# Two adaLN layers: latent attention, routed experts, Toeplitz token mixing, gated feed-forward

A Trainium2 kernel in raw Bass, and a series of changes to it. Each change is traced through the code, then its result is given.

The kernel runs eight phases in the order of `PHASES`, and each phase opens an `nc.Block()` with one instruction stream for each engine that it uses. The tensor engine multiplies and transposes into the eight banks of `g.ps`, the scalar and vector engines evacuate them into SBUF buffers, gpsimd clears buffers, and the sync engine issues most of the DMAs. Inside a phase, hand-written semaphores order the streams: in the loops most thresholds are worked out from the loop variable, such as `2 * it + k + 1` in a `Fori` loop over chunks of 512 tokens. `phase_setup` and `phase_project` allocate their semaphores with `nc.alloc_semaphore` and end with a clear and an all-engine barrier, while the later phases take scoped ones from `nc.semaphore`. The token rows stay in `g.x`, and queries, keys, values and routing weights pass through DRAM tensors such as `g.d_qh` and `g.d_wt`.

## The inputs

The reference program's inputs, by name, type and shape:

~~~text
L0_attn_x: float32 [2, 2048, 256]
L0_attn_W_kv_down: float32 [256, 128]
L0_attn_W_k_up: float32 [128, 256]
L0_attn_W_v_up: float32 [128, 256]
L0_attn_W_q: float32 [256, 256]
L0_attn_W_q_rope: float32 [256, 32]
L0_attn_W_k_rope: float32 [128, 32]
L0_attn_W_o: float32 [256, 256]
L0_ffn_gate_w: float32 [256, 8]
L0_ffn_gate_b: float32 [8]
L0_ffn_w1: float32 [8, 256, 256]
L0_ffn_b1: float32 [8, 256]
L0_ffn_w2: float32 [8, 256, 256]
L0_ffn_b2: float32 [8, 256]
L0_ffn_w3: float32 [8, 256, 256]
L0_ffn_b3: float32 [8, 256]
L0_c: float32 [2, 256]
L0_wmod: float32 [256, 1536]
L1_attn_W_A: float32 [16, 256]
L1_attn_W_V: float32 [256, 256]
L1_attn_W_O: float32 [256, 256]
L1_attn_b_O: float32 [256]
L1_ffn_W_r: float32 [256, 256]
L1_ffn_W_k: float32 [256, 256]
L1_ffn_W_v: float32 [256, 256]
L1_ffn_mu_r: float32 [256]
L1_ffn_mu_k: float32 [256]
L1_c: float32 [2, 256]
L1_wmod: float32 [256, 1536]
~~~

## The kernel

This version passes the check below. Parts that the changes do not touch are left out, as marked.

~~~python
from contextlib import ExitStack
from types import SimpleNamespace
import numpy as np
import concourse.bass as bass
from concourse import mybir
ALU = mybir.AluOpType
ACT = mybir.ActivationFunctionType
AX = mybir.AxisListType
F32 = mybir.dt.float32
F16 = mybir.dt.float16
BF16 = mybir.dt.bfloat16
P = 128
NB = 2
T = 2048
C = 256
KT = C // P
CH = 512
TPC = CH // P
NCH = T // CH
NT = T // P
NH, HD, DR, DC = 16, 16, 32, 128
HG = 4
NG = NH // HG
E = 8
EPS = 1e-5
INV_SCALE = 1.0 / float(np.sqrt(HD + DR))
NEG = -1.0e30
SHIFT_UNIT = 64.0
SA, CA, GA, SB, CB, GB = range(6)
# ... lines 30 to 32 left out
    def at(self, base):
        self.base, self.n = base, 0
# ... lines 35 to 62 left out
LN_LINKS = 2
def phase_setup(nc, g):
    with ExitStack() as c:
        def sb(n, s, d=F32):
            return c.enter_context(nc.sbuf_tensor("su_" + n, s, d))
        sems = []
        def sem(n):
            sems.append(nc.alloc_semaphore(n))
            return sems[-1]
        wmod = sb("wmod", [P, 2, KT, 6 * C])
        cT = sb("cT", [P, 2, KT, NB])
        ec = sb("ec", [P, 2, KT, NB])
# ... lines 75 to 80 left out
        bo1 = sb("bo1", [1, C])
        wv1 = sb("wv1", [P, KT, C])
        msk32 = sb("msk32", [P, 2, P])
        s_x = sem("su_x")
        s_ld = sem("su_loads")
        s_exp = sem("su_exp")
        s_silu = sem("su_silu")
        s_mod = sem("su_mod")
        s_gate = sem("su_gate")
        s_gate_free = sem("su_gate_free")
        s_chain = sem("su_chain")
        ps = g.ps
        NLD = 9
        block = c.enter_context(nc.Block())
        @block.sync
        def _(sp):
            sp.dma_start(cT[:, :, :, :], g.i_cT).then_inc(s_ld, 16)
            sp.dma_start(wmod[:, 0], g.i_wmod0.rearrange("(k p) n -> p k n", p=P)).then_inc(s_ld, 16)
            sp.dma_start(g.x[:, 0:NT, :], g.i_x[0:T, :].rearrange("(t p) c -> p t c", p=P)).then_inc(s_x, 16)
            sp.dma_start(g.x[:, NT:, :], g.i_x[T:, :].rearrange("(t p) c -> p t c", p=P)).then_inc(s_x, 16)
            sp.dma_start(g.ident[:, :], g.i_ident).then_inc(s_ld, 16)
            sp.dma_start(msk32[:, :, :], g.i_mask).then_inc(s_ld, 16)
            sp.wait_ge(s_x, 32)
        @block.scalar
        def _(act):
            act.dma_start(wmod[:, 1], g.i_wmod1.rearrange("(k p) n -> p k n", p=P)).then_inc(s_ld, 16)
            act.dma_start(wo0[:, :, :], g.i_wo0.rearrange("g p n -> p g n")).then_inc(s_ld, 16)
            act.dma_start(wo1[:, :, :], g.i_wo1.rearrange("(k p) n -> p k n", p=P)).then_inc(s_ld, 16)
            act.dma_start(bo1[:, :], g.i_bo1).then_inc(s_ld, 16)
            act.dma_start(wv1[:, :, :], g.i_wv1.rearrange("(k p) n -> p k n", p=P)).then_inc(s_ld, 16)
            act.wait_ge(s_ld, 16 * NLD)
            act.activation(ec[:, :, :, :], cT[:, :, :, :], ACT.Exp, scale=-1.0).then_inc(s_exp, 1)
        @block.vector
        def _(dve):
# ... lines 115 to 148 left out
        def _(pe):
            pe.wait_ge(s_silu, 1)
            for l in range(2):
                for j, chunk in enumerate((SA, CA, SB, CB)):
                    for k in range(KT):
                        o = ((l * 4 + j) * KT + k) * NB
                        for kk in range(KT):
                            w0 = chunk * C + k * P
                            ins = pe.matmul(ps[:, 0, o:o + NB], wmod[:, l, kk, w0:w0 + P], sc[:, l, kk, :],
                                            start=(kk == 0), stop=(kk == KT - 1))
            ins.then_inc(s_mod, 1)
            for l in range(2):
                for b in range(NB):
                    for j, chunk in enumerate((GA, GB)):
                        for kk in range(KT):
                            ins = pe.matmul(ps[:, 1 + l * NB + b, j * C:(j + 1) * C],
                                            sc[:, l, kk, b:b + 1].to_broadcast([P, P]),
                                            wmod[:, l, kk, chunk * C:(chunk + 1) * C],
                                            start=(kk == 0), stop=(kk == KT - 1))
                    ins.then_inc(s_gate, 1)
    nc.clear_and_free_semaphores(sems)
    nc.all_engine_barrier()
def phase_project(nc, g):
    with ExitStack() as c:
        def sb(n, s, d=F32):
            return c.enter_context(nc.sbuf_tensor("pj_" + n, s, d))
        sems = []
        def sem(n):
            sems.append(nc.alloc_semaphore("pj_" + n))
            return sems[-1]
        ps = g.ps
        wkv = sb("wkv", [P, KT, DC])
        wq = sb("wq", [P, KT, C])
# ... lines 182 to 203 left out
        NBANK = 6
# ... lines 205 to 211 left out
        NST = 11
        OUTS = ["ckv", "q0", "q1", "qr", "kr", "k0", "k1", "v0", "v1"]
        NO = len(OUTS)
# ... lines 215 to 219 left out
        block = c.enter_context(nc.Block())
        @block.gpsimd
        def _(pool):
            pool.memset(g.bq[:, :, :], 0.0).then_inc(init_done, 1)
            pool.memset(g.bk[:, :, :], 0.0).then_inc(init_done, 1)
            pool.memset(va[:, :, :, :, HD:32], 1.0).then_inc(init_done, 1)
        @block.sync
        def _(sp):
            for dst, src in ((wkv[:, :, :], g.i_wkv.rearrange("(k p) n -> p k n", p=P)),
                             (wq[:, :, :], g.i_wq.rearrange("(k p) n -> p k n", p=P)),
                             (wqr[:, :, :], g.i_wqr.rearrange("(k p) n -> p k n", p=P)),
                             (wkr[:, :], g.i_wkr), (wku[:, :], g.i_wku), (wvu[:, :], g.i_wvu),
                             (cs[:, :], g.i_cs)):
                sp.dma_start(dst, src).then_inc(w_ld, 16)
            with sp.Fori(0, NCH) as it:
                for b in range(NB):
                    cols = bass.ds(b * T + it * CH, CH)
                    sp.wait_ge(rope_ready[b], 2 * it + 2)
                    sp.dma_start(g.d_qrh[:, cols], roth[0:32, b, 0, :]).then_inc(stored[b], 16)
                    sp.dma_start(g.d_krh[:, cols], roth[0:32, b, 1, :]).then_inc(stored[b], 16)
                    sp.wait_ge(hi_ready[b], 4 * it + 4)
                    sp.wait_ge(lo_ready[b], 4 * it + 4)
                    for n, (dh, dl) in enumerate(((g.d_qh, g.d_ql), (g.d_kh, g.d_kl))):
                        for k in range(KT):
                            sp.dma_start(dh[k * P:(k + 1) * P, cols], hi[:, b, n, k, :]).then_inc(stored[b], 16)
                            sp.dma_start(dl[k * P:(k + 1) * P, cols], lo[:, b, n, k, :]).then_inc(stored[b], 16)
                    sp.wait_ge(va_ready[b], 2 * it + 2)
                    sp.dma_start(g.d_va[:, bass.ds(b * NT + it * TPC, TPC), :],
                                 va[:, b].rearrange("p t h d -> p t (h d)")).then_inc(stored[b], 16)
            for b in range(NB):
                sp.wait_ge(stored[b], 16 * NST * NCH)
        @block.vector
        def _(dve):
            ch = Chain(dve, chain_s)
            links = LN_LINKS + 2 * 3
            dve.wait_ge(w_ld, 16 * 7)
            dve.wait_ge(init_done, 3)
            with dve.Fori(0, NCH) as it:
                for b in range(NB):
                    ch.at((it * NB + b) * links)
                    dve.wait_ge(tr_done[b], 2 * it)
                    ln_rows(dve, ch, g.x, b * NT + it * TPC, hn[:, b], ln, b, it).then_inc(hn_ready[b], 1)
                    dve.wait_ge(stored[b], 16 * NST * it)
                    cols = bass.ds(it * CH, CH)
                    def low(name, n, k, i):
# ... lines 265 to 285 left out
                    low("k1", 1, 1, 3)
        @block.scalar
        def _(act):
            act.wait_ge(init_done, 3)
            with act.Fori(0, NCH) as it:
                for b in range(NB):
                    ln_root(act, ln, g.eps, b, it)
                    for k in range(KT):
                        act.wait_ge(tr_done[b], 2 * it + k + 1)
                        act.activation(ht[:, b, k, :], ps[:, k, :], ACT.Identity, scale=g.mod[:, 0, 1, k, b:b + 1],
                                       bias=g.mod[:, 0, 0, k, b:b + 1]).then_inc(ht_ready[b], 1)
                    def ready(name):
                        bk, _, o = slot(b, name)
                        act.wait_ge(out_ready, it * NB * NO + o + 1)
                        return ps[:, 2 + bk, :]
                    act.activation(ckv[:, b, :], ready("ckv"), ACT.Copy).then_inc(ckv_ready[b], 1)
                    act.wait_ge(stored[b], 16 * NST * it)
                    act.activation(hi[:, b, 0, 0, :], ready("q0"), ACT.Copy).then_inc(hi_ready[b], 1)
                    act.activation(hi[:, b, 0, 1, :], ready("q1"), ACT.Copy).then_inc(hi_ready[b], 1)
                    act.activation(hi[:, b, 1, 0, :], ready("k0"), ACT.Copy).then_inc(hi_ready[b], 1)
                    act.activation(hi[:, b, 1, 1, :], ready("k1"), ACT.Copy).then_inc(hi_ready[b], 1)
                    for j, name in enumerate(("v0", "v1")):
                        act.activation(va[:, b, 2 * j:2 * j + 2, :, 0:HD].rearrange("p t h d -> p (t h) d"),
                                       ready(name).rearrange("p (n d) -> p n d", d=HD),
                                       ACT.Copy).then_inc(va_ready[b], 1)
        @block.tensor
        def _(pe):
            pe.wait_ge(w_ld, 16 * 7)
            with pe.Fori(0, NCH) as it:
                for b in range(NB):
# ... lines 316 to 325 left out
                    def readers(bk, turn):
# ... lines 327 to 340 left out
                        return [(va_ready[bb], 2 * i - (name == "v0") if not back else 2 * i)]
                    pe.wait_ge(ht_ready[b], 2 * it + 2)
                    def product(name, pairs):
                        freed(name)
# ... lines 345 to 362 left out
                            ins = pe.matmul(ps[:, 2 + bk, t * C:(t + 1) * C], ckv[:, b, tok:tok + P], wvu[:, :],
                                            start=True, stop=True)
                        ins.then_inc(out_ready, 1)
    nc.clear_and_free_semaphores(sems)
    nc.all_engine_barrier()
def attn_steps():
    return [(qc, kb) for qc in reversed(range(NCH)) for kb in range(TPC * (qc + 1))]
def max_items():
    return [(h, qb, j) for qb in range(NT) for h in range(HG) for j in range(qb // TPC + 1)]
def phase_attention(nc, g):
    STEPS, ITEMS = attn_steps(), max_items()
    NS, NI = len(STEPS), len(ITEMS)
    M0, MPER = 4, 5
    M_END = M0 + (NI + MPER - 1) // MPER
# ... lines 377 to 382 left out
    SLOTS = max(w_slot) + 1
    W_USES = 2 * NCH
    USES = W_USES + 1
    w_use = {s: sum(1 for r in w_slot if r < s) + (1 if M_END + 1 < s else 0) for s in w_slot}
    m_use = sum(1 for r in w_slot if r <= M_END + 1)
    with ExitStack() as c:
        def sb(n, s, d=F32):
            return c.enter_context(nc.sbuf_tensor("at_" + n, s, d))
        def sem(n):
            return c.enter_context(nc.semaphore("at_" + n))
# ... lines 393 to 406 left out
        once = sem("once")
        ld = [sem(f"ld{b}") for b in range(NB)]
        shift_ld = [sem(f"shift_ld{b}") for b in range(NB)]
        mx_ready, mx_done = sem("mx_ready"), sem("mx_done")
        mm_init, mm_ready, mt_ready = sem("mm_init"), sem("mm_ready"), sem("mt_ready")
        small_free = sem("small_free")
        sc_ready = [sem(f"sc_ready{f}") for f in range(2)]
# ... lines 414 to 416 left out
        O, SMALL, MAXB = 4, 5, 6
        NLD = 7
        masks = g.maskb
        block = c.enter_context(nc.Block())
        def units(eng, body):
# ... lines 422 to 425 left out
            body(NG - 1, 1, True)
        def index(grp, b):
            return grp * NB + b
        @block.gpsimd
        def _(pool):
            pool.memset(sq[:, :, :, :], 0.0).then_inc(init_q, 1)
            pool.memset(sk[0:96, :, :, :], 0.0).then_inc(init_k, 1)
            pool.wait_ge(init_k, 1)
            pool.memset(sk[96:P, :, :, :], SHIFT_UNIT).then_inc(init_k, 1)
        @block.sync
        def _(sp):
            sp.wait_ge(init_q, 1)
            sp.wait_ge(init_k, 2)
            for b in range(NB):
                for h in range(HG):
                    sp.dma_start(sq[16:48, b, h, :], g.d_qrh[:, b * T:(b + 1) * T]).then_inc(once, 16)
                    sp.dma_start(sk[16:48, b, h, :], g.d_krh[:, b * T:(b + 1) * T]).then_inc(once, 16)
            def load(grp, b):
                rows = bass.ds(grp * (HG * HD), HG * HD)
                cols = slice(b * T, (b + 1) * T)
                def heads(d):
                    return d[rows, cols].rearrange("(h d) n -> d h n", d=HD)
                if not (isinstance(grp, int) and grp == 0):
                    sp.wait_ge(pv_done[(NS - 1) % 2], (index(grp - 1, b) + 1) * (NS // 2))
                for dst, src in ((sq[0:16, b], g.d_qh), (sk[0:16, b], g.d_kh), (sq[48:64, b], g.d_ql),
                                 (sk[48:64, b], g.d_kh), (sq[64:80, b], g.d_qh), (sk[64:80, b], g.d_kl)):
                    sp.dma_start(dst, heads(src)).then_inc(ld[b], 16)
                sp.dma_start(vl[:, b], g.d_va[:, b * NT:(b + 1) * NT, bass.ds(grp * (HG * 32), HG * 32)])\
                  .then_inc(ld[b], 16)
            def shift(grp, b, use):
                sp.wait_ge(small_free, use)
                sp.dma_start(sq[P - 1:P, b].rearrange("p h (t q) -> p (h t) q", q=P), mr[:, b, :])\
                  .then_inc(shift_ld[b], 16)
            load(0, 0)
            load(0, 1)
            shift(0, 0, 1)
            def after(grp, b):
                return index(grp, b) * USES + 1 + m_use + 1
            with sp.Fori(0, NG - 1) as grp:
                shift(grp, 1, after(grp, 0))
                load(grp + 1, 0)
                shift(grp + 1, 0, after(grp, 1))
                load(grp + 1, 1)
            shift(NG - 1, 1, after(NG - 1, 0))
        @block.tensor
        def _(pe):
            def maxima(v, grp, b, i):
                h, qb, j = ITEMS[i]
                lo, hi_ = j * CH, min(j * CH + CH, (qb + 1) * P)
# ... lines 475 to 550 left out
        def _(act):
            def body(grp, b, last):
                u = index(grp, b)
                for n, (qc, kb) in enumerate(STEPS):
                    off = max(kb - TPC * qc, 0) * P
                    act.wait_ge(pv_done[n % 2], u * (NS // 2) + n // 2)
                    for f in range(2):
                        act.wait_ge(sc_ready[f], u * NS + n + 1)
                        act.activation(pr[:, n % 2, f, :, off:CH], ps[:, 2 * f:2 * f + 2, off:CH], ACT.Exp,
                                       scale=INV_SCALE).then_inc(exp_done[f], 1)
            units(act, body)
# ... lines 562 to 615 left out
def phase_route(nc, g):
    with ExitStack() as c:
        def sb(n, s, d=F32):
            return c.enter_context(nc.sbuf_tensor("ro_" + n, s, d))
        def sem(n):
            return c.enter_context(nc.semaphore("ro_" + n))
# ... lines 622 to 647 left out
        def _(sp):
            sp.dma_start(gw[:, :, :], g.i_gw.rearrange("(k p) e -> p k e", p=P)).then_inc(w_ld, 16)
            sp.dma_start(gbias[:, :], g.i_gb).then_inc(w_ld, 16)
            sp.dma_start(before[:, :, :], g.i_before).then_inc(w_ld, 16)
            sp.wait_ge(wt_ready, 1)
            sp.dma_start(g.d_wt, wt[:, :, :].rearrange("e b n -> e (b n)")).then_inc(stored, 16)
            sp.wait_ge(stored, 16)
# ... lines 655 to 687 left out
        def _(act):
            act.wait_ge(w_ld, 48)
            with act.Fori(0, NCH) as it:
                for b in range(NB):
                    cols = bass.ds(b * T + it * CH, CH)
                    ln_root(act, ln, g.eps, b, it)
                    for k in range(KT):
                        act.wait_ge(tr_done[b], 2 * it + k + 1)
                        act.activation(g.ht[:, k, cols], ps[:, k, :], ACT.Identity, scale=g.mod[:, 0, 3, k, b:b + 1],
                                       bias=g.mod[:, 0, 2, k, b:b + 1]).then_inc(ht_ready[b], 1)
                    act.wait_ge(gate_done[b], it + 1)
                    act.activation(lg[:, b, bass.ds(it * CH, CH)], ps[0:E, 2 + b, :], ACT.Identity,
                                   bias=gbias[:, 0:1]).then_inc(lg_ready[b], 1)
            for b in range(NB):
                act.wait_ge(nmax_ready, b + 1)
                act.activation(lg[:, b, :], lg[:, b, :], ACT.Exp, bias=nmax[:, b:b + 1],
                               accum_out=gsum[:, b:b + 1]).then_inc(soft_ready, 1)
            for n in range(NB * NCH):
                act.wait_ge(it_done, n + 1)
                act.activation(g.chosen[:, n // NCH, (n % NCH) * CH:(n % NCH + 1) * CH], ps[0:E, 1 + n % 4, :],
                               ACT.Copy).then_inc(it_ready, 1)
# ... lines 709 to 738 left out
def phase_experts(nc, g):
    with ExitStack() as c:
        def sb(n, s, d=F32):
            return c.enter_context(nc.sbuf_tensor("ex_" + n, s, d))
        def sem(n):
            return c.enter_context(nc.semaphore("ex_" + n))
# ... lines 745 to 748 left out
        h1 = sb("h1", [P, 2, KT, CH])
        h2 = sb("h2", [P, 2, KT, CH])
        h3 = sb("h3", [P, 2, KT, CH])
        vacc = sb("vacc", [P, 2, KT, NB * NCH])
        vt = sb("vt", [P, E, KT])
        vtk = sb("vtk", [P, KT, E])
        vg = sb("vg", [E, NB, C])
        NC_ = NB * NCH
        NBODY = 2 * NC_
# ... lines 758 to 765 left out
        SEQ = [(l, s - l) for s in range(NBODY + 2) for l in range(3) if 0 <= s - l < NBODY]
        PAIR = {key: n % 4 for n, key in enumerate(SEQ)}
        NLD = 5
        block = c.enter_context(nc.Block())
        @block.sync
        def _(sp):
            with sp.Fori(0, E // 2) as it:
                for p in range(2):
                    e = it * 2 + p
                    sp.wait_ge(vt_done[p], it)
                    for l, src in enumerate((g.i_w1, g.i_w2, g.i_w3)):
                        sp.dma_start(w[:, p, l], src[bass.ds(e, 1)].rearrange("e (k p) o -> p (e k) o", p=P))\
                          .then_inc(ld[p], 16)
                    sp.dma_start(bias[:, p], g.i_b[bass.ds(e, 1)].rearrange("e p l k -> p (e l) k"))\
                      .then_inc(ld[p], 16)
                    sp.dma_start(wb[:, p, :], g.d_wt[bass.ds(e, 1), :].to_broadcast([P, NB * T])).then_inc(ld[p], 16)
        @block.tensor
        def _(pe):
            with pe.Fori(0, E // 2) as it:
                for n, (l, cc) in enumerate(SEQ):
                    p, chunk = cc // NC_, cc % NC_
                    if l == 0 and chunk == 0:
                        pe.wait_ge(ld[p], (it + 1) * (16 * NLD))
                    left = [0 if n == 0 else None] * 3
                    if n >= 4:
                        left[SEQ[n - 4][0]] = SEQ[n - 4][1] + 1
                    if l:
                        left[l - 1] = max(left[l - 1] or 0, cc + 1)
                    for m in range(3):
                        if left[m] is None:
                            continue
                        if m < 2:
                            pe.wait_ge(act_h[m], it * NBODY + left[m])
                            pe.wait_ge(dve_h[m], it * NBODY + left[m])
                        else:
                            pe.wait_ge(dve_y, it * NBODY + left[m])
                    src = (g.ht[:, :, chunk * CH:(chunk + 1) * CH], h1[:, cc % 2], h2[:, cc % 2])[l]
                    for o in range(KT):
                        for k in range(KT):
                            ins = pe.matmul(ps[:, 2 * PAIR[l, cc] + o, :], w[:, p, l, k, o * P:(o + 1) * P], src[:, k, :],
                                            start=(k == 0), stop=(k == KT - 1))
                    ins.then_inc(ready[l], 1)
            pe.wait_ge(v_ready, 1)
            for k in range(KT):
                ins = pe.transpose(ps[0:E, 0, k * P:(k + 1) * P], vtk[:, k, :], g.ident[:, :])
            ins.then_inc(v_tr, 1)
            for n in range(NB * NT // 2):
                b = n // (NT // 2)
                pe.wait_ge(v_ready, 2 + b)
                if n >= 4:
                    pe.wait_ge(x_done, n - 3)
# ... lines 817 to 822 left out
        def _(act):
            with act.Fori(0, E // 2) as it:
                for s in range(NBODY + 3):
                    for l, h in ((0, h1), (1, h2)):
                        cc = s - l
                        if 0 <= cc < NBODY:
                            act.wait_ge(ready[l], it * NBODY + cc + 1)
                            act.activation(h[:, cc % 2, 0, :], ps[:, 2 * PAIR[l, cc], :], ACT.Relu,
                                           bias=bias[:, cc // NC_, l, 0:1]).then_inc(act_h[l], 1)
                    cc = s - 3
                    if 0 <= cc < NBODY:
                        p = cc // NC_
                        if cc % NC_ == 0:
                            act.wait_ge(vt_done[p], it)
                        act.wait_ge(dve_y, it * NBODY + cc + 1)
                        for o in range(KT):
                            ins = act.activation(h3[:, cc % 2, o, :], h3[:, cc % 2, o, :], ACT.Relu,
                                                 accum_out=vacc[:, p, o, cc % NC_:cc % NC_ + 1])
                        ins.then_inc(act_v, 1)
        @block.vector
        def _(dve):
            ch = Chain(dve, chain_s)
            with dve.Fori(0, E // 2) as it:
                for s in range(NBODY + 4):
                    for l, h in ((0, h1), (1, h2)):
                        cc = s - l
                        if 0 <= cc < NBODY:
                            dve.wait_ge(ready[l], it * NBODY + cc + 1)
                            dve.tensor_scalar(h[:, cc % 2, 1, :], ps[:, 2 * PAIR[l, cc] + 1, :],
                                              bias[:, cc // NC_, l, 1:2], 0.0, ALU.add, ALU.max).then_inc(dve_h[l], 1)
                    cc = s - 2
                    if 0 <= cc < NBODY:
                        p, chunk = cc // NC_, cc % NC_
                        dve.wait_ge(ready[2], it * NBODY + cc + 1)
                        dve.wait_ge(act_v, it * NBODY + max(cc - 1, 0))
                        for o in range(KT):
                            ins = dve.scalar_tensor_tensor(h3[:, cc % 2, o, :], ps[:, 2 * PAIR[2, cc] + o, :],
                                                           bias[:, p, 2, o:o + 1], wb[:, p, chunk * CH:(chunk + 1) * CH],
                                                           ALU.add, ALU.mult)
                        ins.then_inc(dve_y, 1)
                    cc = s - 4
                    if 0 <= cc < NBODY and cc % NC_ == NC_ - 1:
                        p = cc // NC_
                        dve.wait_ge(act_v, it * NBODY + cc + 1)
                        dve.tensor_reduce(vt[:, bass.ds(it * 2 + p, 1), :].rearrange("p e k -> p (e k)"),
                                          vacc[:, p], AX.X, ALU.add).then_inc(vt_done[p], 1)
            dve.wait_ge(vt_done[1], E // 2)
            dve.tensor_copy(vtk[:, :, :], vt[:, :, :].rearrange("p e k -> p k e")).then_inc(v_ready, 1)
            dve.wait_ge(v_tr, 1)
            for b in range(NB):
                dve.tensor_tensor(vg[:, b, :], ps[0:E, 0, 0:C], g.gb0[:, b, :], ALU.mult).then_inc(v_ready, 1)
            for n in range(NB * NT // 2):
                dve.wait_ge(o_ready, n + 1)
# ... lines 876 to 878 left out
def phase_mix(nc, g):
    with ExitStack() as c:
        def sb(n, s, d=F32):
            return c.enter_context(nc.sbuf_tensor("mi_" + n, s, d))
        def sem(n):
            return c.enter_context(nc.semaphore("mi_" + n))
# ... lines 885 to 910 left out
        @block.gpsimd
        def _(pool):
            pool.memset(zero[:, :, :], 0.0).then_inc(zn_ready, 1)
        @block.sync
        def _(sp):
            sp.dma_start(wa[:, :, :], g.i_wa.rearrange("(k p) h -> p k h", p=P)).then_inc(w_ld, 16)
            sp.dma_start(wv[:, :, :], g.i_wv.rearrange("(k p) n -> p k n", p=P)).then_inc(w_ld, 16)
            sp.wait_ge(zn_ready, 1 + NB)
            sp.dma_start(g.d_z[:, :, 0:P], zero[:, :, :]).then_inc(zstored, 16)
            sp.dma_start(g.d_z[:, :, P:], z[:, :, :]).then_inc(zstored, 16)
            sp.wait_ge(zstored, 32)
            with sp.Fori(0, NH // 2) as it:
                for p in range(2):
                    for b in range(NB):
                        sp.wait_ge(mix_done[p][b], it)
                        row = g.d_z[bass.ds(it * 2 + p, 1), b, 1:1 + T]
                        src = bass.AP(row.tensor, row.offset, [[1, P], [1, T]])
                        sp.dma_start(tz[:, p, b, :], src).then_inc(toep_ld[p][b], 16)
        @block.vector
        def _(dve):
            ch = Chain(dve, chain_s)
            with dve.Fori(0, NCH) as it:
                for b in range(NB):
                    ch.at((it * NB + b) * LN_LINKS)
                    dve.wait_ge(tr_done[b], 2 * it)
                    ln_rows(dve, ch, g.x, b * NT + it * TPC, hn[:, b], ln, b, it).then_inc(hn_ready[b], 1)
                    for j in range(2):
                        dve.wait_ge(v_done[b], 2 * it + j + 1)
                        dve.tensor_copy(vn[:, bass.ds(b * NT + it * TPC + 2 * j, 2), :],
                                        ps[:, 4 + 2 * b + j, :].rearrange("p (t c) -> p t c", t=2)).then_inc(v_ready[b], 1)
            ch.at(NCH * NB * LN_LINKS)
            for b in range(NB):
                dve.wait_ge(z_ready[b], NCH)
                ins = dve.tensor_reduce(nmax[:, b:b + 1], z[:, b, :], AX.X, ALU.max, negate=True)
                ins.then_inc(nmax_ready, 1)
            dve.wait_ge(exp_ready, NB)
            ch.link(dve.reciprocal(zrec[:, :], zsum[:, :]))
            for b in range(NB):
                dve.tensor_scalar(z[:, b, :], z[:, b, :], zrec[:, b:b + 1], None, ALU.mult).then_inc(zn_ready, 1)
            with dve.Fori(0, NH // 2) as it:
                for p in range(2):
                    for b in range(NB):
                        dve.wait_ge(mix_done[p][b], it + 1)
                        dve.tensor_copy(g.mixed[:, b * NT:(b + 1) * NT, bass.ds((it * 2 + p) * HD, HD)],
                                        ps[:, 2 * p + b, 0:C].rearrange("p (t d) -> p t d", d=HD))\
                           .then_inc(mix_read[p][b], 1)
        @block.scalar
        def _(act):
            with act.Fori(0, NCH) as it:
                for b in range(NB):
                    ln_root(act, ln, g.eps, b, it)
                    for k in range(KT):
                        act.wait_ge(tr_done[b], 2 * it + k + 1)
                        act.activation(backwards(ht[:, b, k, :]), ps[:, k, :].rearrange("p (t n) -> p t n", n=P),
                                       ACT.Identity, scale=g.mod[:, 1, 1, k, b:b + 1],
                                       bias=g.mod[:, 1, 0, k, b:b + 1]).then_inc(ht_ready[b], 1)
                    act.wait_ge(z_done[b], it + 1)
                    act.activation(z[:, b, bass.ds(it * CH, CH)].rearrange("h (t n) -> h t n", n=P),
                                   backwards(ps[0:NH, 2 + b, :]), ACT.Copy,
                                   scale=float(HD) ** -0.5).then_inc(z_ready[b], 1)
            for b in range(NB):
                act.wait_ge(nmax_ready, b + 1)
                act.activation(z[:, b, :], z[:, b, :], ACT.Exp, bias=nmax[:, b:b + 1],
                               accum_out=zsum[:, b:b + 1]).then_inc(exp_ready, 1)
        @block.tensor
        def _(pe):
            pe.wait_ge(w_ld, 32)
            with pe.Fori(0, NCH) as it:
                for b in range(NB):
                    pe.wait_ge(hn_ready[b], it + 1)
                    for k in range(KT):
                        pe.wait_ge(ht_ready[1 - b], 2 * it + 2 * b)
                        for t in range(TPC):
                            ins = pe.transpose(ps[:, k, t * P:(t + 1) * P], hn[:, b, t, k * P:(k + 1) * P], g.ident[:, :])
                        ins.then_inc(tr_done[b], 1)
                    pe.wait_ge(ht_ready[b], 2 * it + 2)
                    pe.wait_ge(z_ready[b], it)
                    for k in range(KT):
                        ins = pe.matmul(ps[0:NH, 2 + b, :], wa[:, k, :], ht[:, b, k, :], start=(k == 0), stop=(k == KT - 1))
                    ins.then_inc(z_done[b], 1)
                    for j in range(2):
                        pe.wait_ge(v_ready[b], 2 * it + j)
                        for t in range(2):
                            tok = (2 * j + t) * P
                            for k in range(KT):
                                ins = pe.matmul(ps[:, 4 + 2 * b + j, t * C:(t + 1) * C], ht[:, b, k, tok:tok + P],
                                                wv[:, k, :], start=(k == 0), stop=(k == KT - 1))
                        ins.then_inc(v_done[b], 1)
            for b in range(NB):
                pe.wait_ge(v_ready[b], 2 * NCH)
            with pe.Fori(0, NH // 2) as it:
                for p in range(2):
                    for b in range(NB):
                        pe.wait_ge(toep_ld[p][b], (it + 1) * 16)
                        pe.wait_ge(mix_read[p][b], it)
                        for d in range(NT):
                            ins = pe.matmul(ps[:, 2 * p + b, d * HD:C], tz[:, p, b, d * P:(d + 1) * P],
                                            vn[:, b * NT:(b + 1) * NT - d, bass.ds((it * 2 + p) * HD, HD)],
                                            start=(d == 0), stop=(d == NT - 1))
                        ins.then_inc(mix_done[p][b], 1)
def phase_mix_out(nc, g):
    with ExitStack() as c:
        def sem(n):
            return c.enter_context(nc.semaphore("mo_" + n))
        ps = g.ps
        at = c.enter_context(nc.sbuf_tensor("mo_at", [P, 2, KT, CH], F32))
        st = c.enter_context(nc.sbuf_tensor("mo_st", [P, NB * NT, 6], F32))
        sd = c.enter_context(nc.sbuf_tensor("mo_sd", [P, NB * NT], F32))
        tr_done, at_ready, o_ready, x_done = sem("tr_done"), sem("at_ready"), sem("o_ready"), sem("x_done")
        st_done, var_ready, root_ready = sem("st_done"), sem("var_ready"), sem("root_ready")
        N = NB * NCH
        block = c.enter_context(nc.Block())
        @block.tensor
        def _(pe):
            def turn(n):
                for k in range(KT):
                    if n:
                        pe.wait_ge(at_ready, KT * (n - 1) + k + 1)
                    for t in range(TPC):
                        ins = pe.transpose(ps[:, k, t * P:(t + 1) * P], g.mixed[:, n * TPC + t, k * P:(k + 1) * P],
                                           g.ident[:, :])
                    ins.then_inc(tr_done, 1)
            turn(0)
            for n in range(N):
                b = n // NCH
                if n + 1 < N:
                    turn(n + 1)
                pe.wait_ge(at_ready, KT * (n + 1))
                for j in range(2):
                    m = 2 * n + j
                    if m >= 4:
                        pe.wait_ge(x_done, m - 3)
                    for t in range(2):
                        tok = (2 * j + t) * P
                        out = ps[:, 2 + m % 4, t * C:(t + 1) * C]
                        for k in range(KT):
                            pe.matmul(out, at[:, n % 2, k, tok:tok + P], g.wo1g[:, b, k, :], start=(k == 0), stop=False)
                        ins = pe.matmul(out, g.ones1[:, :], g.bo1g[:, b, :], start=False, stop=True)
                    ins.then_inc(o_ready, 1)
        @block.scalar
        def _(act):
            for n in range(N):
                if n >= 2:
                    act.wait_ge(o_ready, 2 * (n - 1))
                for k in range(KT):
                    act.wait_ge(tr_done, KT * n + k + 1)
                    act.activation(at[:, n % 2, k, :], ps[:, k, :], ACT.Copy).then_inc(at_ready, 1)
            act.wait_ge(var_ready, 1)
            act.activation(sd[:, :], g.mv[:, :, 1], ACT.Sqrt, bias=g.eps[:, 0:1]).then_inc(root_ready, 1)
        @block.vector
        def _(dve):
            for m in range(2 * N):
                dve.wait_ge(o_ready, m + 1)
                xs = g.x[:, 2 * m:2 * m + 2, :]
                dve.tensor_tensor(xs, xs, ps[:, 2 + m % 4, :].rearrange("p (t c) -> p t c", t=2), ALU.add)\
                   .then_inc(x_done, 1)
                dve.wait_ge(x_done, m + 1)
                for t in range(2 * m, 2 * m + 2):
                    ins = dve.bn_stats(st[:, t, :], g.x[:, t, :])
            ins.then_inc(st_done, 1)
            dve.wait_ge(st_done, 1)
            for t in range(NB * NT):
                ins = dve.bn_aggr(g.mv[:, t, :], st[:, t, :])
            ins.then_inc(var_ready, 1)
            dve.wait_ge(root_ready, 1)
            dve.reciprocal(g.rs[:, :], sd[:, :])
def phase_ffn(nc, g):
    with ExitStack() as c:
        def sb(n, s, d=F32):
            return c.enter_context(nc.sbuf_tensor("ff_" + n, s, d))
        def sem(n):
            return c.enter_context(nc.semaphore("ff_" + n))
# ... lines 1083 to 1110 left out
        def _(pool):
            pool.memset(ht[:, :, :, CH:CH + 1], 0.0).then_inc(zero_done, 1)
            with pool.Fori(0, NCH) as it:
                for b in range(NB):
                    pool.wait_ge(v_done[b], 2 * it)
                    for k in range(KT):
                        pool.wait_ge(kr_ready[b], 2 * it + k + 1)
                        pool.tensor_tensor(ka[:, b, k, :], kr[:, b, k, :], kr[:, b, k, :], ALU.mult)\
                            .then_inc(ka_ready[b], 1)
        @block.sync
        def _(sp):
            sp.dma_start(wr[:, :, :], g.i_wr.rearrange("(k p) n -> p k n", p=P)).then_inc(w_ld, 16)
            sp.dma_start(wk[:, :, :], g.i_wk.rearrange("(k p) n -> p k n", p=P)).then_inc(w_ld, 16)
            sp.dma_start(mu[:, :, :], g.i_mu).then_inc(w_ld, 16)
            with sp.Fori(0, NCH) as it:
                for b in range(NB):
                    sp.wait_ge(y_ready[b], 2 * it + 2)
                    sp.dma_start(g.out[bass.ds(b * T + it * CH, CH), :].rearrange("(t p) c -> p t c", p=P), y[:, b])\
                      .then_inc(stored[b], 16)
            for b in range(NB):
                sp.wait_ge(stored[b], 16 * NCH)
        @block.vector
        def _(dve):
            ch = Chain(dve, chain_s)
# ... lines 1135 to 1138 left out
            with dve.Fori(0, NCH) as it:
                for b in range(NB):
                    ch.at((it * NB + b) * links + 1)
                    dve.wait_ge(tr_done[b], 2 * it)
                    for t in range(TPC):
                        tile = b * NT + it * TPC + t
                        ins = dve.tensor_scalar(hn[:, b, t, :], g.x[:, tile, :], g.mv[:, tile, 0:1], g.rs[:, bass.ds(tile, 1)],
                                                ALU.subtract, ALU.mult)
                    ins.then_inc(hn_ready[b], 1)
                    dve.wait_ge(ht_ready[b], 3 * it + 3)
                    for q in range(2):
                        for k in range(KT):
                            ins = dve.tensor_scalar(xp[:, q, k, :], ht[:, b, k, 0:CH], omu[:, q, k:k + 1], None, ALU.mult)
                    ch.link(ins)
                    for q in range(2):
                        for k in range(KT):
                            ins = dve.scalar_tensor_tensor(xm[:, b, q, k, :], ht[:, b, k, 1:CH + 1], mu[:, q, k:k + 1],
                                                           xp[:, q, k, :], ALU.mult, ALU.add)
                    ins.then_inc(xm_ready[b], 1)
                    dve.wait_ge(stored[b], 16 * it)
                    for j in range(2):
                        dve.wait_ge(r_ready[b], 2 * it + j + 1)
                        dve.wait_ge(v_done[b], 2 * it + j + 1)
                        ys = y[:, b, 2 * j:2 * j + 2, :]
                        ch.link(dve.tensor_tensor(ys, r[:, b, 2 * j:2 * j + 2, :],
                                                  ps[:, 4 + j, :].rearrange("p (t c) -> p t c", t=2), ALU.mult))
                        dve.tensor_tensor(ys, ys, g.x[:, bass.ds(b * NT + it * TPC + 2 * j, 2), :], ALU.add)\
                           .then_inc(y_ready[b], 1)
        @block.scalar
        def _(act):
            act.wait_ge(zero_done, 1)
            with act.Fori(0, NCH) as it:
                for b in range(NB):
                    act.wait_ge(xm_ready[b], it)
                    act.activation(ht[:, b, :, 0:1], ht[:, b, :, CH:CH + 1], ACT.Copy).then_inc(ht_ready[b], 1)
                    act.wait_ge(ht_ready[b], 3 * it + 1)
                    for k in range(KT):
                        act.wait_ge(tr_done[b], 2 * it + k + 1)
                        act.activation(ht[:, b, k, 1:CH + 1], ps[:, k, :], ACT.Identity, scale=g.mod[:, 1, 3, k, b:b + 1],
                                       bias=g.mod[:, 1, 2, k, b:b + 1]).then_inc(ht_ready[b], 1)
                    for k in range(KT):
                        act.wait_ge(k_done[b], 2 * it + k + 1)
                        act.activation(kr[:, b, k, :], ps[:, 2 + k, :], ACT.Relu).then_inc(kr_ready[b], 1)
                    for j in range(2):
                        act.wait_ge(r_done[b], 2 * it + j + 1)
                        act.activation(r[:, b, 2 * j:2 * j + 2, :], ps[:, 6 + j, :].rearrange("p (t c) -> p t c", t=2),
                                       ACT.Sigmoid).then_inc(r_ready[b], 1)
# ... lines 1186 to 1221 left out
PHASES = (phase_setup, phase_project, phase_attention, phase_route, phase_experts, phase_mix, phase_mix_out, phase_ffn)
def adaln_two_layers(nc, args, out):
    g = SimpleNamespace(out=out, **{"i_" + name: ap for name, ap in args.items()})
    with ExitStack() as c:
        def sb(n, s, d=F32):
            return c.enter_context(nc.sbuf_tensor(n, s, d))
        def dram(n, s, d):
            return nc.dram_tensor(n, s, d).ap()
        g.ps = c.enter_context(nc.psum_tensor("ps", [P, 8, 512], F32))
# ... lines 1231 to 1252 left out
        with ExitStack() as a:
            g.bq = a.enter_context(nc.sbuf_tensor("bq", [P, NB, T], F16))
            g.bk = a.enter_context(nc.sbuf_tensor("bk", [P, NB, T], F16))
            phase_project(nc, g)
            phase_attention(nc, g)
        with ExitStack() as a:
            g.ht = a.enter_context(nc.sbuf_tensor("ht_all", [P, KT, NB * T], F32))
            g.chosen = a.enter_context(nc.sbuf_tensor("chosen", [E, NB, T], F32))
            phase_route(nc, g)
            phase_experts(nc, g)
        with ExitStack() as a:
            g.mixed = a.enter_context(nc.sbuf_tensor("mixed", [P, NB * NT, C], F32))
# ... lines 1265 to 1296 left out
def kernel(**inputs):
# ... lines 1298 to 1303 left out
    for name, a in host.items():
        arrays["in_" + name] = np.ascontiguousarray(a)
        args[name] = nc.dram_tensor("in_" + name, a.shape, F32, kind="ExternalInput").ap()
    out = nc.dram_tensor("out", (NB * T, C), F32, kind="ExternalOutput").ap()
# ... lines 1308 to 1311 left out
~~~

## The check

Each version is built for the chip and then run in the instruction-level simulator with its race detector on. The run must end, and the outputs must be finite and agree with the reference within bounds. A version can fail by a data race (a PSUM bank conflict among them), a semaphore race, a deadlock, NaN or inf, wrong values, a read of memory that it has not written, or a refusal by the build. The simulator fills memory that was never written with NaN and refuses most reads of bytes that still belong to an earlier tile.

## Change 1, to the kernel above

~~~diff
--- before.py
+++ after.py
@@ -166,8 +166,6 @@
                                             wmod[:, l, kk, chunk * C:(chunk + 1) * C],
                                             start=(kk == 0), stop=(kk == KT - 1))
                     ins.then_inc(s_gate, 1)
-    nc.clear_and_free_semaphores(sems)
-    nc.all_engine_barrier()
 def phase_project(nc, g):
     with ExitStack() as c:
         def sb(n, s, d=F32):
~~~

The change removes `nc.clear_and_free_semaphores(sems)` and `nc.all_engine_barrier()` from the end of `phase_setup`, so its semaphores keep their values and stay allocated. Two things are to be checked: whether every access of `phase_setup` to `ps` and its `su_` buffers is ordered before `phase_project` reuses that memory, and whether the semaphores of all later phases can be allocated apart from those still held.

Nine loads count on `s_ld`, four from sync and five from scalar, and `act.wait_ge(s_ld, 16 * NLD)` waits for all 144. `sp.wait_ge(s_x, 32)` waits for both loads of `g.x`. The compute sits inside `nc.Block()`, which the `with` closes before `phase_project` opens its own. `phase_mix` shows what that close does: its tensor engine waits for `mix_read[p][b]` up to 7 of 8, yet `turn(0)` of `phase_mix_out` reads `g.mixed` with no wait and no printed barrier call between. The kernel passes the race check, so the close joins finished work. The accesses of `phase_setup` are therefore over when `phase_project` starts.

Eight `su_` semaphores now stay allocated. Their numbers go to nobody else, so a leftover 144 can satisfy no later wait. The Trainium skill's page "Trainium Architecture — The Big Picture" gives 256 semaphores per core; some of them are reserved. `phase_project` still returns its own, the later phases scope theirs, and `phase_mix` uses 32 in its printed lines. Eight held numbers leave ample room.

Verdict: it passes the check.

Result: the version passed the check.

## Change 2, to the kernel above

~~~diff
--- before.py
+++ after.py
@@ -749,6 +749,7 @@
         h1 = sb("h1", [P, 2, KT, CH])
         h2 = sb("h2", [P, 2, KT, CH])
         h3 = sb("h3", [P, 2, KT, CH])
+        junk = sb("junk", [P, CH])
         vacc = sb("vacc", [P, 2, KT, NB * NCH])
         vt = sb("vt", [P, E, KT])
         vtk = sb("vtk", [P, KT, E])
@@ -786,19 +787,20 @@
                     p, chunk = cc // NC_, cc % NC_
                     if l == 0 and chunk == 0:
                         pe.wait_ge(ld[p], (it + 1) * (16 * NLD))
-                    left = [0 if n == 0 else None] * 3
+                    if l:
+                        pe.wait_ge(act_h[l - 1], it * NBODY + cc + 1)
+                        pe.wait_ge(dve_h[l - 1], it * NBODY + cc + 1)
                     if n >= 4:
-                        left[SEQ[n - 4][0]] = SEQ[n - 4][1] + 1
-                    if l:
-                        left[l - 1] = max(left[l - 1] or 0, cc + 1)
-                    for m in range(3):
-                        if left[m] is None:
-                            continue
-                        if m < 2:
-                            pe.wait_ge(act_h[m], it * NBODY + left[m])
-                            pe.wait_ge(dve_h[m], it * NBODY + left[m])
+                        ol, oc = SEQ[n - 4]
+                        if ol < 2:
+                            pe.wait_ge(act_h[ol], it * NBODY + oc + 1)
+                            pe.wait_ge(dve_h[ol], it * NBODY + oc + 1)
                         else:
-                            pe.wait_ge(dve_y, it * NBODY + left[m])
+                            pe.wait_ge(dve_y, it * NBODY + oc + 1)
+                    elif n == 0:
+                        pe.wait_ge(act_h[1], it * NBODY)
+                        pe.wait_ge(dve_h[1], it * NBODY)
+                        pe.wait_ge(dve_y, it * NBODY)
                     src = (g.ht[:, :, chunk * CH:(chunk + 1) * CH], h1[:, cc % 2], h2[:, cc % 2])[l]
                     for o in range(KT):
                         for k in range(KT):
@@ -836,7 +838,7 @@
                             act.wait_ge(vt_done[p], it)
                         act.wait_ge(dve_y, it * NBODY + cc + 1)
                         for o in range(KT):
-                            ins = act.activation(h3[:, cc % 2, o, :], h3[:, cc % 2, o, :], ACT.Relu,
+                            ins = act.activation(junk[:, :], h3[:, cc % 2, o, :], ACT.Relu,
                                                  accum_out=vacc[:, p, o, cc % NC_:cc % NC_ + 1])
                         ins.then_inc(act_v, 1)
         @block.vector
~~~

The change sends the scalar engine's `ACT.Relu` output in `phase_experts` to a new buffer `junk` instead of `h3`, and rewrites the tensor engine's waits without the `left` list. Two things are to be checked: whether successive writes of `junk` need no ordering beyond the scalar engine's own, and whether the rewritten waits cover every earlier access to the `ps` pair and `h1`/`h2` slots each product uses.

For each `cc` the loop `for o in range(KT)` issues two activations, and both now write all 512 columns of `junk[:, :]`. Only the second carries `.then_inc(act_v, 1)`, and the scalar engine waits for nothing between them. In the kernel above the two wrote `h3[:, cc % 2, 0, :]` and `h3[:, cc % 2, 1, :]`, different bytes. The Trainium skill's page "ScalarE: Activation LUTs" states that back-to-back ACTIVATEs overlap, so issue order does not finish the first write. Already at `cc` = 0 the `o` = 1 write of `junk` is unordered with the `o` = 0 write, a data race. No sum would change: `junk` is only written, and the sums go to different columns of `vacc`.

For `n >= 4` the tensor engine waits for the readers of product `n - 4`, whose `ps` pair it reuses. Of 48 products per trip the last four are (2, 13), (1, 15), (2, 14) and (2, 15), and at `n == 0` the waits on `act_h[1]`, `dve_h[1]` and `dve_y` cover them. Both writers of `h1` or `h2` are awaited at `cc + 1`. These waits hold, so the race lies in `junk` alone.

Verdict: it fails with a data race.

Result: the version failed with a data race.

~~~text
RaceCondition: Single-core race (core 0)
WRITE(ex_junk) without proper synchronization with prior op WRITE(ex_junk) which is Activation instruction #776, but this WRITE is only synchronized with Activation instructions through #772.
Prior Instruction I-10530 : ACT Activation wait:S[ex_dve_y]>=R[Activation_tmp_10506] out=[dt.float32@ex_junk_set:[[512, 128], [1, 512]], dt.float32@ex_vacc_set:[[32, 128], [1, 1]]] in=[dt.float32@ex_h3_set:[[2048, 128], [1, 512]], 0, 1, 0] func=ActivationFunctionType.Relu 
Current Instruction I-10531 : ACT Activation out=[dt.float32@ex_junk_set:[[512, 128], [1, 512]], dt.float32@ex_vacc_set+8:[[32, 128], [1, 1]]] in=[dt.float32@ex_h3_set+512:[[2048, 128], [1, 512]], 0, 1, 0] func=ActivationFunctionType.Relu  update:S[ex_act_v]++1
~~~

## Change 3, to the kernel above

~~~diff
--- before.py
+++ after.py
@@ -833,8 +833,8 @@
                     if 0 <= cc < NBODY:
                         p = cc // NC_
                         if cc % NC_ == 0:
-                            act.wait_ge(vt_done[p], it)
-                        act.wait_ge(dve_y, it * NBODY + cc + 1)
+                            act.wait_ge(vt_done[p], it + 1)
+                        act.wait_ge(dve_y, it * NBODY + cc + 2)
                         for o in range(KT):
                             ins = act.activation(h3[:, cc % 2, o, :], h3[:, cc % 2, o, :], ACT.Relu,
                                                  accum_out=vacc[:, p, o, cc % NC_:cc % NC_ + 1])
@@ -854,7 +854,7 @@
                     if 0 <= cc < NBODY:
                         p, chunk = cc // NC_, cc % NC_
                         dve.wait_ge(ready[2], it * NBODY + cc + 1)
-                        dve.wait_ge(act_v, it * NBODY + max(cc - 1, 0))
+                        dve.wait_ge(act_v, it * NBODY + max(cc - 1, 0) + 1)
                         for o in range(KT):
                             ins = dve.scalar_tensor_tensor(h3[:, cc % 2, o, :], ps[:, 2 * PAIR[2, cc] + o, :],
                                                            bias[:, p, 2, o:o + 1], wb[:, p, chunk * CH:(chunk + 1) * CH],
@@ -863,10 +863,10 @@
                     cc = s - 4
                     if 0 <= cc < NBODY and cc % NC_ == NC_ - 1:
                         p = cc // NC_
-                        dve.wait_ge(act_v, it * NBODY + cc + 1)
+                        dve.wait_ge(act_v, it * NBODY + cc + 2)
                         dve.tensor_reduce(vt[:, bass.ds(it * 2 + p, 1), :].rearrange("p e k -> p (e k)"),
                                           vacc[:, p], AX.X, ALU.add).then_inc(vt_done[p], 1)
-            dve.wait_ge(vt_done[1], E // 2)
+            dve.wait_ge(vt_done[1], E // 2 + 1)
             dve.tensor_copy(vtk[:, :, :], vt[:, :, :].rearrange("p e k -> p k e")).then_inc(v_ready, 1)
             dve.wait_ge(v_tr, 1)
             for b in range(NB):
@@ -913,6 +913,8 @@
             pool.memset(zero[:, :, :], 0.0).then_inc(zn_ready, 1)
         @block.sync
         def _(sp):
+            for s in (*mix_done[0], *mix_done[1], *tr_done, *ht_ready, *z_ready, *v_ready, *mix_read[0], *mix_read[1]):
+                sp.sem_inc(s, 1)
             sp.dma_start(wa[:, :, :], g.i_wa.rearrange("(k p) h -> p k h", p=P)).then_inc(w_ld, 16)
             sp.dma_start(wv[:, :, :], g.i_wv.rearrange("(k p) n -> p k n", p=P)).then_inc(w_ld, 16)
             sp.wait_ge(zn_ready, 1 + NB)
@@ -922,7 +924,7 @@
             with sp.Fori(0, NH // 2) as it:
                 for p in range(2):
                     for b in range(NB):
-                        sp.wait_ge(mix_done[p][b], it)
+                        sp.wait_ge(mix_done[p][b], it + 1)
                         row = g.d_z[bass.ds(it * 2 + p, 1), b, 1:1 + T]
                         src = bass.AP(row.tensor, row.offset, [[1, P], [1, T]])
                         sp.dma_start(tz[:, p, b, :], src).then_inc(toep_ld[p][b], 16)
@@ -932,7 +934,7 @@
             with dve.Fori(0, NCH) as it:
                 for b in range(NB):
                     ch.at((it * NB + b) * LN_LINKS)
-                    dve.wait_ge(tr_done[b], 2 * it)
+                    dve.wait_ge(tr_done[b], 2 * it + 1)
                     ln_rows(dve, ch, g.x, b * NT + it * TPC, hn[:, b], ln, b, it).then_inc(hn_ready[b], 1)
                     for j in range(2):
                         dve.wait_ge(v_done[b], 2 * it + j + 1)
@@ -940,7 +942,7 @@
                                         ps[:, 4 + 2 * b + j, :].rearrange("p (t c) -> p t c", t=2)).then_inc(v_ready[b], 1)
             ch.at(NCH * NB * LN_LINKS)
             for b in range(NB):
-                dve.wait_ge(z_ready[b], NCH)
+                dve.wait_ge(z_ready[b], NCH + 1)
                 ins = dve.tensor_reduce(nmax[:, b:b + 1], z[:, b, :], AX.X, ALU.max, negate=True)
                 ins.then_inc(nmax_ready, 1)
             dve.wait_ge(exp_ready, NB)
~~~

The change raises wait thresholds on `vt_done`, `dve_y` and `act_v` in `phase_experts` and on some `phase_mix` semaphores by one, and adds `sp.sem_inc` calls in `phase_mix`. Two things are to be checked: whether `vt_done`, `dve_y` and `act_v` can reach the raised thresholds when they are waited for, and whether every `phase_mix` wait on a semaphore that `sp.sem_inc` raises counts the extra one.

`act_v` is raised by the scalar engine's second `h3` activation of a `cc`, at `s` = `cc` + 3. `vt_done[0]` is raised by the vector engine's `tensor_reduce` at `cc` = 7, which is `s` = 11. In trip 0 the vector engine reaches `cc` = 0 at `s` = 2 and waits for `act_v` to be `max(cc - 1, 0) + 1` = 1. The scalar engine reaches `cc` = 0 at `s` = 3 and first waits for `vt_done[0]` to be `it + 1` = 1.

Both counts are 0. The vector engine cannot go from `s` = 2 to `s` = 11 without the scalar engine's activation, and that activation stands behind the reduction at `s` = 11. The circle is closed. Separately, `vt_done[1]` gets four increments, and the final wait asks for `E // 2 + 1` = 5.

In `phase_mix`, `sp.sem_inc` raises `mix_done[p][b]`, but `dve.wait_ge(mix_done[p][b], it + 1)` is unchanged, so in trip 0 the copy can read `ps` before the product. That second fault lies in the next phase, which `phase_experts` never lets start.

Verdict: it deadlocks.

Result: the version deadlocked.

~~~text
DeadlockException: Deadlock detected!
simulate(): machine quiescent with 23 timeline(s) still parked — deadlock:
  Core 0: DVE waits for ACT, ACT waits for DVE.
  The program has branches, so an instruction said to be still to come may never run.
  Core 0: DVE is stuck at I-10631 (TensorScalarPtr, kernel.py:859): ex_act_v (Sem157) is 0 and must be >= 1. ACT I-10479 (Activation, kernel.py:839) would add 1, but comes 2 instructions after I-10477, where ACT is stuck; 15 more instructions would add to it.
  Core 0: ACT is stuck at I-10477 (EventSemaphore, just before kernel.py:839): ex_vt_done0 (Sem158) is 0 and must be >= 1. DVE I-10724 (TensorReduce, kernel.py:867) would add 1, but comes 57 instructions after I-10631, where DVE is stuck.
  Core 0: PL is stuck at I-108
~~~
